# A change to a kernel

A Trainium2 kernel in raw Bass. Each change is traced through the code before it is run; then its result is given, and at the end why.

## The inputs

From the reference program:

~~~python
kernel_name = 'mk_prb_d2_jaxref_r8_b79b87'
~~~

The reference program's inputs, by name, type and shape:

~~~text
L0_attn_x: float32 [2, 2048, 256]
L0_attn_norm1_w: float32 [256]
L0_attn_wq: float32 [256, 128]
L0_attn_wk: float32 [256, 128]
L0_attn_wv: float32 [256, 256]
L0_attn_gk_w1: float32 [256, 16]
L0_attn_gk_w2: float32 [16, 128]
L0_attn_gk_b: float32 [128]
L0_attn_wg: float32 [256, 256]
L0_attn_gnorm_w: float32 [32]
L0_attn_wo: float32 [256, 256]
L0_attn_ffn_norm_w: float32 [256]
L0_attn_w_gate: float32 [256, 704]
L0_attn_w_up: float32 [256, 704]
L0_attn_w_down: float32 [704, 256]
L0_ffn_gate_w: float32 [14, 256]
L0_ffn_cls_w: float32 [14, 256]
L0_ffn_extra_scale: float32 [14]
L0_ffn_extra_bias: float32 [14]
L0_ffn_wg: float32 [14, 176, 256]
L0_ffn_wu: float32 [14, 176, 256]
L0_ffn_wd: float32 [14, 256, 176]
L0_ffn_sg: float32 [352, 256]
L0_ffn_su: float32 [352, 256]
L0_ffn_sd: float32 [256, 352]
L1_attn_norm_w: float32 [256]
L1_attn_in_proj_w: float32 [6448, 256]
L1_attn_conv_w: float32 [3072, 4]
L1_attn_conv_b: float32 [3072]
L1_attn_dt_bias: float32 [48]
L1_attn_A_log: float32 [48]
L1_attn_D_param: float32 [48]
L1_attn_inner_norm_w: float32 [3072]
L1_attn_out_proj_w: float32 [256, 3072]
L1_attn_conv_state: float32 [1, 3072, 3]
L1_attn_ssm_state: float32 [1, 48, 128, 64]
L1_ffn_router_w: float32 [256, 16]
L1_ffn_gate_w: float32 [16, 256, 96]
L1_ffn_up_w: float32 [16, 256, 96]
L1_ffn_down_w: float32 [16, 96, 256]
~~~

## The kernel

This version passes the check below. Parts that the changes do not touch are left out, as marked.

~~~python
from contextlib import ExitStack
import concourse.bass as bass
from concourse import mybir
F32 = mybir.dt.float32
F32R = mybir.dt.float32r
U32 = mybir.dt.uint32
I32 = mybir.dt.int32
ACT = mybir.ActivationFunctionType
ALU = mybir.AluOpType
AX = mybir.AxisListType
P = 128
B, T, D = 2, 2048, 256
KD = D // P
TS = 512
NS = T // TS
NJ = TS // P
# ... lines 17 to 22 left out
NB, NB1 = 80, 48
HM, PH, NST = 48, 64, 128
DI = HM * PH
NCT = DI // P
NR = 4
MLP_W = 2 * KD * P + D
MP_IN, MP_OUT = 2 * KD * P, D
# ... lines 30 to 34 left out
XW = D + XTRA
FIRST_ROW = max(NB, B * NB1) * P
OUT_ROWS = FIRST_ROW + 2 * B * T
# ... lines 38 to 70 left out
def program(nc, xT, table, gla_w, gla_wo, wbc, moe0, ffn0, moe1, mamba, a_dram, outT):
    ctx = ExitStack()
    with ctx:
        pool = [ctx.enter_context(nc.semaphore(f"sig{i}")) for i in range(118)]
        assert [s.num for s in pool] == list(range(pool[0].num, pool[0].num + len(pool)))
        def sb(name, shape, dt=F32, where=ctx):
            return where.enter_context(nc.sbuf_tensor(name, shape, dt))
        bank = ctx.enter_context(nc.psum_tensor("bank", [P, 8, TS], F32))
        tab = sb("tab", [P, TABLE_W])
        def col(name):
            a, b = _cols[name]
            return tab[:, a:b]
        def colk(name, k=KD):
            return col(name).rearrange("p (k c) -> p k c", k=k)
        ident = col("ident")
        swdge = {n: ctx.enter_context(nc.semaphore(n)) for n in
                 [f"group{r}" for r in range(4)] + [f"put{r}" for r in range(4)] + [f"home{a}{r}" for a in range(2) for r in range(4)] +
                 ["vec", "ordered0", "ordered1"] + [f"sent{b}{r}" for b in range(B) for r in range(4)]}
        down_drams = (nc.dram_tensor("down0_scratch", (2, IN0 // 2, E0, D), F32, kind="Internal").ap(),
                      nc.dram_tensor("down1_scratch", (IN1, NE, D), F32, kind="Internal").ap())
        vec_dram = nc.dram_tensor("vec_scratch", (P, NCT, 12), F32, kind="Internal").ap()
# ... lines 92 to 99 left out
        wi_dram = nc.dram_tensor("ssm_wi_split", (NCT, P, 2 * MP_IN), F32, kind="Internal").ap()
        wo_dram = nc.dram_tensor("ssm_wo_split", (NCT, P, 2 * MP_OUT), F32, kind="Internal").ap()
        a_drams = (a_dram, nc.dram_tensor("a_scratch1", (HM, T), F32, kind="Internal").ap())
        ea_drams = tuple(nc.dram_tensor(f"ea_scratch{b}", (HM, T), F32, kind="Internal").ap() for b in range(B))
        dec_dram = nc.dram_tensor("dec_scratch", (B * NS * HM * NJ,), F32, kind="Internal").ap()
        f_dram = nc.dram_tensor("f_scratch", (B * NS, 2, P, KD, TS), F32, kind="Internal").ap()
        ffn_dram = nc.dram_tensor("ffn_split", (ffn0.shape[0] + -(-SH0 // P), P, 2 * MLP_W), F32, kind="Internal").ap()
        acc_dram = nc.dram_tensor("acc_scratch", (B, P, KD, T), F32, kind="Internal").ap()
# ... lines 108 to 111 left out
        out1_dram = nc.dram_tensor("expert1_scratch", (OUT_ROWS, D), F32, kind="Internal").ap()
# ... lines 113 to 120 left out
        st = {n: sb(n, shape) for n, shape in (
            ("b_tok", [P, B * T // P, NST]),
            ("c_feat", [P, B * T]),
            ("cb", [P, B * T // P, P]),
            ("a_tok", [P, B * T // P, HM]),
            ("w_tok", [P, B * T // P, HM]))}
        with ExitStack() as own:
            disp1 = {n: sb("disp1_" + n, shape, dt, own) for n, shape, dt in (
                ("place", [P, 2, B * T // P], U32), ("expert", [P, B * NB1], I32), ("of_block", [P, B * NB1], F32))}
            x_all = sb("x_all", [P, B * T // P, XW], F32, own)
# ... lines 131 to 137 stand in the diff
    def eg(a):
        return a.rearrange("p (e g) -> p e g", e=E)
# ... lines 140 to 153 left out
    dve.tensor_tensor(below, upto, total, ALU.subtract).then_inc(p, 1)
    dve.tensor_scalar(parts.unsqueeze(2), eg(upto)[:, :, NG - 1:NG], 1.0 / P, (P - 0.5) / P, ALU.mult, ALU.add).then_inc(p, 1)
    made(8)
    dve.tensor_tensor(eg(sel), parts.unsqueeze(2).broadcast_to([P, E, NG]),
                      numbers[:, 1, 0:NG].unsqueeze(1).broadcast_to([P, E, NG]), ALU.is_ge).then_inc(p, 1)
    made(9)
    dve.tensor_reduce(blocks.unsqueeze(2), eg(sel), AX.X, ALU.add).then_inc(p, 1)
# ... lines 161 to 163 left out
    dve.tensor_tensor(first, upto_b, blocks, ALU.subtract).then_inc(p, 1)
    for i in range(2):
        dve.tensor_tensor(past[i], numbers[:, 1, i * HB:(i + 1) * HB].unsqueeze(2).broadcast_to([P, HB, E]),
                          upto_b.unsqueeze(1).broadcast_to([P, HB, E]), ALU.is_gt).then_inc(p, 1)
# ... lines 168 to 196 left out
def layer0(nc, pool, bank, xT, gla_w, gla_wo, ffn0, m_dram, ffn_dram, wi_dram, wo_dram, acc_dram, moe0, moe1, down_drams, rows_dram,
           sorted_dram, disp, swdge, col, colk):
    G = B * NS
# ... lines 200 to 202 left out
    NG = G * NJ
    MLP, RF = MLP_W, 3
    with ExitStack() as own:
        def sb(name, shape, dt=F32):
            return own.enter_context(nc.sbuf_tensor("l0_" + name, shape, dt))
# ... lines 208 to 219 left out
        ph = Phase(nc, pool)
# ... lines 221 to 266 left out
        RX = 4
# ... lines 268 to 273 left out
        x_tok = xo[:].rearrange("p k t -> p (k t)").rearrange("p (j d) -> p j d", d=D)
# ... lines 275 to 281 left out
        ph = Phase(nc, pool)
# ... lines 283 to 285 left out
        def done(eng, name, g, per=1):
            if g >= 0:
                eng.wait_ge(ph[name], (g + 1) * per)
        def has(g):
            return 0 <= g < G
# ... lines 291 to 296 left out
        def at(g):
            return g // NS, slice(g % NS * TS, (g % NS + 1) * TS)
# ... lines 299 to 312 left out
        with nc.Block(no_gpsimd_drain=True) as block:
            @block.sync
            def _(sp):
                def fetch(n):
                    done(sp, "low", n - 1)
                    if n < NF:
                        sp.dma_start(s_raw[:, 0:MLP], ffn0[n]).then_inc(ph["s_raw"], 16)
                    elif n < NT:
                        parts = parts_of(n - NF)
                        R = len(parts)
                        tiles = moe0[parts[0]:parts[0] + R]
                        for q in range(2 * KD):
                            sp.dma_start(s_raw[:, q * P:q * P + R * 16].rearrange("p (r c) -> p r c", r=R),
                                         tiles[:, :, q * P + 8 * E0:(q + 1) * P].rearrange("r p c -> p r c")).then_inc(ph["s_raw"], 16)
                        for r in range(R):
                            sp.dma_start(s_raw[r * 16:r * 16 + 16, 2 * KD * P:MLP],
                                         tiles[r, 8 * E0:P, 2 * KD * P:MLP]).then_inc(ph["s_raw"], 16)
                        if R < 8:
                            w = P - R * 16
                            sp.dma_start(s_raw[:, 0:2 * KD * P].rearrange("p (q c) -> p q c", q=2 * KD)[:, :, R * 16:P],
                                         zeros[:, 0:2 * KD * w].rearrange("p (q c) -> p q c", q=2 * KD)).then_inc(ph["s_raw"], 16)
                            sp.dma_start(s_raw[R * 16:P, 2 * KD * P:MLP], zeros[R * 16:P, 0:D]).then_inc(ph["s_raw"], 16)
                    else:
                        sp.dma_start(s_raw[:], m_dram[n - NT, :, 0:MP_CS]).then_inc(ph["s_raw"], 16)
                def keep(n):
                    if n is None:
                        return
                    done(sp, "low", n)
                    if n + 1 < SPLITS:
                        fetch(n + 1)
                    if n < NT:
                        sp.dma_start(ffn_dram[n], s_out[:].bitcast(F32)).then_inc(ph["s_kept"], 16)
                    else:
                        parts = s_out[:].bitcast(F32).rearrange("p (h c) -> p h c", h=2)
                        sp.dma_start(wi_dram[n - NT].rearrange("p (h c) -> p h c", h=2), parts[:, :, 0:MP_IN]).then_inc(ph["s_kept"], 16)
                        sp.dma_start(wo_dram[n - NT].rearrange("p (h c) -> p h c", h=2), parts[:, :, MP_IN:MLP]).then_inc(ph["s_kept"], 16)
# ... lines 349 to 367 left out
                def kept_sum(g):
                    bb, ts = at(g)
# ... lines 370 to 384 left out
                for k in BEATS:
# ... lines 386 to 394 left out
                    if has(a + 1) and a >= 0:
                        bb, ts = at(a + 1)
# ... lines 397 to 419 left out
                bb, ts = at(G - 1)
# ... lines 421 to 645 left out
            def _(act):
# ... lines 647 to 649 left out
                def turned(c):
# ... lines 651 to 988 left out
                    dve.tensor_tensor_scan(cum[:], col("scan64"), g_m[:], 0.0, ALU.mult, ALU.add).then_inc(ph["cum"], 1)
# ... lines 990 to 1035 left out
                    dve.tensor_tensor(base[:, c % 3], bank[:, 0:2, :], base[:, c % 3], ALU.add).then_inc(ph["acc"], 1)
# ... lines 1037 to 1109 left out
def experts(nc, pool, bank, moe0, down_dram, sorted_dram, sorted1_dram, out_dram, disp, swdge, col):
# ... lines 1111 to 1113 left out
    with ExitStack() as own:
        def sb(name, shape, dt=F32, where=own):
            return where.enter_context(nc.sbuf_tensor("ex_" + name, shape, dt))
# ... lines 1117 to 1162 left out
        with ExitStack() as blocks:
            RX, RO, RH = 4, 4, 8
# ... lines 1165 to 1173 left out
            XT, UG, HT, OUT = 0, 2, 4, 6
            ph = Phase(nc, pool)
            def done(eng, name, n):
                if n >= 0:
                    eng.wait_ge(ph[name], n + 1)
            def has(n):
                return 0 <= n < NB
# ... lines 1181 to 1331 left out
def front(nc, pool, bank, wbc, acc_dram, rows_out, sorted_dram, f_dram, a_drams, ea_drams, dec_dram, home, disp1, swdge,
          st, x_all, col, colk):
    G = B * NS
    NG = NS * NJ
    with ExitStack() as own:
        def sb(name, shape, dt=F32):
            return own.enter_context(nc.sbuf_tensor("fr_" + name, shape, dt))
        w_hi, w_lo = sb("bc_hi", [P, KD, D], F32R), sb("bc_lo", [P, KD, D], F32R)
        neg_a, small = sb("neg_a", [HM, 2]), sb("small", [P, 1])
        RA = 3
        acc = sb("acc", [P, RA, KD, TS])
        ring = sb("ring", [P, 2, NJ, 2, D])
# ... lines 1344 to 1356 left out
        ph = Phase(nc, pool)
        def done(eng, name, g, per=1):
            if g >= 0:
                eng.wait_ge(ph[name], (g + 1) * per)
        def has(g):
            return 0 <= g < G
        def at(g):
            return g // NS, slice(g % NS * TS, (g % NS + 1) * TS)
# ... lines 1365 to 1374 left out
        with nc.Block(no_gpsimd_drain=True) as block:
            @block.sync
            def _(sp):
                def fetch(g):
                    bb, ts = at(g)
                    if g >= RA:
                        sp.wait_ge(ph[f"kept{g % RA}"], g // RA * 16)
                    sp.dma_start(acc[:, g % RA], acc_dram[bb, :, :, ts]).then_inc(ph[f"acc{g % RA}"], 16)
                def expert_rows(g):
                    done(sp, "turned", g - 2)
                    sp.dma_start(ring[:, g % 2].rearrange("p j c d -> p j (c d)"),
                                 rows_out[FIRST_ROW + 2 * g * TS:FIRST_ROW + 2 * (g + 1) * TS].rearrange("(j p c) d -> p j (c d)", p=P, c=2))\
                        .then_inc(ph[f"in{g % 2}"], 16)
# ... lines 1388 to 1391 left out
                for k in BEATS:
# ... lines 1393 to 1397 left out
                    if has(b):
                        bb, ts = at(b)
# ... lines 1400 to 1404 left out
                    if has(c):
                        bb, ts = at(c)
# ... lines 1407 to 1416 left out
            def _(pe):
                def rows_turned(a):
                    done(pe, "x_tok", a - 3)
                    pe.wait_ge(ph[f"in{a % 2}"], (a // 2 + 1) * 16)
                    for j in range(NJ):
                        for k in range(KD):
                            for c in range(2):
                                i = pe.matmul(bank[:, k, j * P:(j + 1) * P], ring[:, a % 2, j, c, k * P:(k + 1) * P], col("ident"),
                                              start=c == 0, stop=c == 1)
                    i.then_inc(ph["turned"], 1)
# ... lines 1427 to 1603 left out
            def _(dve):
# ... lines 1605 to 1611 left out
                for k in BEATS:
# ... lines 1613 to 1657 left out
                        dve.tensor_tensor(dt, lnu, d, ALU.add).then_inc(ph["sp"], 1)
# ... lines 1659 to 1674 left out
                        dve.tensor_tensor_scan(a_log, col("scan128")[0:HM], adt, 0.0, ALU.mult, ALU.add).then_inc(ph["a"], 1)
# ... lines 1676 to 1711 left out
                    bb = routed(k + 1)
# ... lines 1713 to 1727 left out
def experts1(nc, pool, bank, moe1, down_dram, sorted_dram, rows_out, acc_dram, disp1, partition, swdge, x_all, col):
    G = B * NS
    NI = moe1.shape[0]
    GU, HH, Q = 2 * IN1, IN1, 8
    N = B * NB1
    NG = NS * NJ
# ... lines 1734 to 1740 left out
    with ExitStack() as own:
        def sb(name, shape, dt=F32, where=own):
            return where.enter_context(nc.sbuf_tensor("ey_" + name, shape, dt))
# ... lines 1744 to 1746 left out
        with ExitStack() as setup:
# ... lines 1748 to 1760 left out
            with nc.Block(no_gpsimd_drain=True) as block:
# ... lines 1762 to 1787 left out
                def _(dve):
                    for i in range(NI):
# ... lines 1790 to 1795 left out
                        for k in range(KD):
                            dve.tensor_tensor(columns(gu_lo, i, k), tile_of(i, k), columns(gu_hi, i, k).bitcast(F32), ALU.subtract)
            ph.clear()
        RX, RO, RH = 4, 4, 8
# ... lines 1800 to 1802 left out
        x_hi, x_lo = sb("x_hi", [P, 2, KD, P], F32R), sb("x_lo", [P, 2, KD, P], F32R)
# ... lines 1804 to 1811 stand in the diff
            if n >= 0:
                eng.wait_ge(ph[name], (n + 1) * per)
        def has(n):
# ... lines 1815 to 1853 stand in the diff
                    if has(n):
                        if n == NB1:
                            sent(sp, 1)
# ... lines 1857 to 1877 stand in the diff
                def turn(n):
                    pe.wait_ge(ph[f"x{n % RX}"], (n // RX + 1) * 16)
                    done(pe, "x_lo", n - 2)
                    for k in range(KD):
                        i = pe.transpose(bank[:, IN + n % 2, k * P:(k + 1) * P], x[:, n % RX, k * P:(k + 1) * P], col("ident"))
# ... lines 1883 to 1895 left out
                def turn_hidden(n):
                    done(pe, "h", n)
                    done(pe, "h_lo", n - 1)
                    pe.transpose(bank[0:HH, HT, 0:P], h[:, n % 2, :], col("ident")).then_inc(ph["ht"], 1)
                def down(n):
# ... lines 1901 to 1905 left out
                    w, v = (t[:, bass.ds(e, 1), :].rearrange("p o d -> p (o d)") for t in (wd_hi, wd_lo))
# ... lines 1907 to 1920 stand in the diff
                        turn(k + 2)
                    if has(k):
                        gate_up(k)
                    if has(k + 1) and (k + 1) % EL == 0:
                        n = min(EL, N - k - 1)
# ... lines 1926 to 1929 left out
                    if has(k - 1):
# ... lines 1931 to 1940 stand in the diff
                    done(act, "xt", n)
# ... lines 1942 to 1952 left out
                def out(n):
                    done(act, "out", n)
                    done(act, "weight", n)
                    if n >= RO:
                        act.wait_ge(swdge[f"home1{n % RO}"], (n // RO) * 16)
                    act.activation(y[:, n % RO], bank[:, OUT, 0:D], ACT.Copy, scale=weight[:, n % RH, :]).then_inc(ph["y"], 1)
# ... lines 1959 to 1968 left out
            def _(pl):
                for n in range(N):
# ... lines 1971 to 1973 left out
                    pl.indirect_dma_start(rows_out[:], bass.IndirectOffsetOnAxis(ap=home[:, n % RH, :], axis=0),
                                          y[:, n % RO], None).then_inc(swdge[f"home1{n % RO}"], 16)
                sent(pl, 0)
                sent(pl, 1)
                for r in range(RO):
                    pl.wait_ge(swdge[f"home1{r}"], N // RO * 16)
            @block.vector
            def _(dve):
                def low(n):
                    done(dve, "x_hi", n)
                    dve.tensor_tensor(x_lo[:, n % 2].rearrange("p k t -> p (k t)"), bank[:, IN + n % 2, 0:D],
                                      x_hi[:, n % 2].rearrange("p k t -> p (k t)").bitcast(F32), ALU.subtract).then_inc(ph["x_lo"], 1)
# ... lines 1986 to 1992 left out
                def hidden_low(n):
                    done(dve, "h_hi", n)
                    dve.scalar_tensor_tensor(h_lo[:, n % 2], bank[0:HH, HT, 0:P], 0.5, h_hi[:, n % 2].bitcast(F32),
                                             ALU.mult, ALU.subtract).then_inc(ph["h_lo"], 1)
                def choice(n):
                    done(dve, "y", n - RH)
                    if n >= RH:
                        dve.wait_ge(swdge[f"home1{n % RO}"], (n // RO - 1) * 16)
                    own_expert(dve, ph, x[:, n % RX, D:XW], disp1["of_block"][:, n:n + 1], mine, spot, n % RH)
                def weigh(n):
                    done(dve, "spot", n)
# ... lines 2004 to 2013 stand in the diff
                        choice(k + 2)
                    if has(k):
                        gated(k)
                    if has(k - 1):
# ... lines 2018 to 2027 stand in the diff
    t["gate"] = sb(tag + "gate", [P, NJ, E0])
    t["m"] = sb(tag + "m", [P, NJ, 4])
    t["top"] = sb(tag + "top", [P, NJ, 8])
# ... lines 2031 to 2037 stand in the diff
        b_tok, c_feat, cb, a_tok, w_tok = (st[n] for n in ("b_tok", "c_feat", "cb", "a_tok", "w_tok"))
        G = B * NS
        N, R, HALF = G * NCT, 3, NCT // 2
# ... lines 2041 to 2050 left out
        part = sb("part", [P, 2, NJ - 1, P])
# ... lines 2052 to 2054 left out
        x_tok, xd = sb("x_tok", [P, NJ, P]), sb("xd", [P, NJ, P])
# ... lines 2056 to 2058 left out
        yz = sb("yz", [P, 2, TS])
        y_hi, y_lo = sb("y_hi", [P, TS], F32R), sb("y_lo", [P, TS], F32R)
        y2, yr = sb("y2", [P, TS]), sb("yr", [P, TS])
# ... lines 2062 to 2067 stand in the diff
                eng.wait_ge(ph[name], (g + 1) * per)
        def landed(eng, name, g, per=16):
            eng.wait_ge(ph[f"{name}{g % R}"], (g // R + 1) * per)
        def has(g):
            return 0 <= g < N
        def step(s):
            return slice(s % NS * TS, (s % NS + 1) * TS)
        def chunk(j):
# ... lines 2076 to 2081 stand in the diff
            @block.sync
            def _(sp):
                def weights_in(g):
                    done(sp, "zp", g - R)
                    sp.dma_start(wi[:, g % R, :].bitcast(F32), wi_dram[g % NCT]).then_inc(ph[f"wi{g % R}"], 16)
                def log_decay(g):
                    done(sp, "arg", g - R)
                    t, s = g % NCT, g // NCT
                    sp.dma_start(a_wide[:, g % R], a_drams[s // NS][2 * t:2 * t + 2, step(s)].partition_broadcast(P))\
                        .then_inc(ph[f"wide{g % R}"], 16)
                def since_start(g):
                    done(sp, "t1", g - R)
                    t, s = g % NCT, g // NCT
                    for h in range(2):
                        src = ea_drams[s // NS][2 * t + h:2 * t + h + 1, step(s)].rearrange("o t -> (o t)")
                        sp.dma_start(ea[h * PH:(h + 1) * PH, g % R], src.partition_broadcast(PH)).then_inc(ph[f"ea{g % R}"], 16)
                def weights_out(g):
                    done(sp, "out", g - R)
                    sp.dma_start(wo[:, g % R, :].bitcast(F32), wo_dram[g % NCT]).then_inc(ph[f"wo{g % R}"], 16)
                def inputs(s):
                    done(sp, "zp", (s - 1) * NCT - 1)
                    for i in range(2):
                        sp.dma_start(f[:, s % 2, i].bitcast(F32), f_dram[s, i]).then_inc(ph[f"f{s % 2}"], 16)
# ... lines 2105 to 2112 stand in the diff
                    sp.dma_start(outT[s // NS, :, :, step(s)], acc[:]).then_inc(ph["kept"], 16)
                def start():
                    done(sp, "state", (NS - 1) * NCT - 1, NJ)
                    done(sp, "inter", (NS - 1) * NCT - 1)
                    sp.dma_start(chain[:, 0], m_dram[:, :, MP_ST:MP_W].rearrange("t p c -> p t c")).then_inc(ph["init"], 16)
                sp.wait_ge(swdge["vec"], 16)
                sp.dma_start(vec[:], vec_dram).then_inc(ph["vec"], 16)
# ... lines 2120 to 2126 left out
                sp.dma_start(chain[:, 0], m_dram[:, :, MP_ST:MP_W].rearrange("t p c -> p t c")).then_inc(ph["init"], 16)
                for k in range(0, N + 1):
                    if has(k + 2):
                        weights_in(k + 2)
                        log_decay(k + 2)
                    if has(k + 1):
# ... lines 2133 to 2138 stand in the diff
                        decays(s + 1)
                    if t == 8 and 0 < s:
                        keep(s - 1)
# ... lines 2142 to 2145 left out
                keep(G - 1)
                done(sp, "kept", G - 1, 16)
            @block.tensor
            def _(pe):
# ... lines 2150 to 2168 left out
                def update(g):
                    done(pe, "xd", g)
                    done(pe, "state", g - 1, NJ)
                    for j in range(NJ):
                        i = pe.matmul(bank[:, UPD, chunk(j)], b_tok[:, g // NCT * NJ + j, :], xd[:, j, :],
                                      start=True, stop=True)
                    i.then_inc(ph["u"], 1)
                def from_state(g):
                    done(pe, "state", g, NJ)
                    done(pe, "t1", g - 1)
                    for j in range(NJ):
# ... lines 2180 to 2185 stand in the diff
                    landed(pe, "wo", g)
                    if t == 0:
                        done(pe, "evac", s - 1)
                    for m in range(KD):
                        a = m * P
                        i = mm3(pe, bank[:, OUT + m, :], (wo[:, g % R, a:a + P], wo[:, g % R, MP_OUT + a:MP_OUT + a + P]),
                                (y_hi[:], y_lo[:]), t == 0, t == LAST)
                    i.then_inc(ph["out"], 1)
# ... lines 2194 to 2204 stand in the diff
                    for j in range(NJ):
                        i = pe.transpose(bank[:, XT, chunk(j)], xs[:, g % 2, chunk(j)], col("ident"))
                    i.then_inc(ph["xt"], 1)
                for k in BEATS:
# ... lines 2209 to 2214 stand in the diff
                    if has(k - 1):
                        scores(k - 1)
                        update(k - 1)
                    if k - 2 in (0, NS * NCT):
# ... lines 2219 to 2224 stand in the diff
                    if has(k - 4):
                        project_out(k - 4)
# ... lines 2227 to 2229 left out
            def _(act):
                def convolve(g):
# ... lines 2232 to 2234 left out
                    if s < G - 1:
                        act.activation(halo[:, t, :], bank[:, X, TS - 3:TS], ACT.Copy).then_inc(ph["halo"], 1)
# ... lines 2237 to 2251 left out
                    if h:
                        i.then_inc(ph["arg"], 1)
# ... lines 2254 to 2259 stand in the diff
                    done(act, "y2", g - 1)
                    act.activation(ys[:], y[:], ACT.Square).then_inc(ph["ys"], 1)
                def decays(g):
                    done(act, "arg", g)
                    for q in range(2):
                        ts = slice(q * TS // 2, (q + 1) * TS // 2)
                        act.activation(mt[:, :, ts], mt[:, :, ts], ACT.Exp, scale=-1.0).then_inc(ph["ex"], 1)
                def output_high(g):
                    done(act, "yz", g)
                    done(act, "out", g - 1)
                    act.activation(y_hi[:], yz[:, g % 2], ACT.Copy).then_inc(ph["y_hi"], 1)
# ... lines 2271 to 2277 stand in the diff
                    done(act, "evac", s - 1)
                    act.activation(yr[:], bank[:, XT, :], ACT.Ln, bias=col("eps5")).then_inc(ph["yr_ln"], 1)
# ... lines 2280 to 2304 left out
            def _(pl):
                def decayed(g):
                    s = g // NCT
                    done(pl, "intra", g - 1)
                    for q in range(2):
                        done(pl, "ex", g * 2 + q)
# ... lines 2311 to 2324 stand in the diff
                    done(pl, "ys", g - 1)
                    done(pl, "yz", g - 1)
# ... lines 2327 to 2329 left out
                    done(pl, "y_lo", g - 2)
                    pl.tensor_tensor(yz[:, g % 2], y[:], zs[:, g % NS], ALU.mult).then_inc(ph["yz"], 1)
# ... lines 2332 to 2340 left out
                def edge(s, half, i):
                    ts = slice(half * HALF, (half + 1) * HALF)
                    n = 6 * (2 * s + half)
                    src = halo[:, ts, :] if s % NS else vec[:, ts, 8:11]
                    def tap(k, width):
# ... lines 2346 to 2348 left out
                    if i < 3:
                        o = (first, first1, first2)[i]
                        pl.tensor_tensor(o[:, ts, :], src[:, :, i:3], tap(i, 3 - i), ALU.mult).then_inc(ph["edge_op"], 1)
                    else:
                        pl.wait_ge(ph["edge_op"], n + i)
                    if i == 3:
                        pl.tensor_tensor(first[:, ts, 0:2], first[:, ts, 0:2], first1[:, ts, :], ALU.add).then_inc(ph["edge_op"], 1)
                    if i == 4:
                        pl.tensor_tensor(first[:, ts, 0:1], first[:, ts, 0:1], first2[:, ts, :], ALU.add).then_inc(ph["edge_op"], 1)
                    if i == 5:
                        pl.tensor_tensor(first[:, ts, :], first[:, ts, :], tap(4, 3), ALU.add).then_inc(ph["edge_op"], 1)
# ... lines 2360 to 2363 left out
                    edge(0, i // 6, i % 6)
# ... lines 2365 to 2371 stand in the diff
                    s, t = k // NCT, k % NCT
                    if 0 <= t - HALF - 1 < 6 and s + 1 < G:
# ... lines 2374 to 2377 left out
            def _(dve):
                def convolve(g):
# ... lines 2380 to 2382 left out
                    dve.scalar_tensor_tensor(cv[:, 0:3], bank[:, X, 0:3], taps[:, t, 3:4], first[:, t, :],
                                             ALU.mult, ALU.add).then_inc(ph["tap"], 1)
                    for k in range(NR - 1):
                        if k:
                            dve.wait_ge(ph["tap"], g * NR + k + 1)
                        a = NR - 1 - k
                        dve.scalar_tensor_tensor(cv[:, a:TS], bank[:, X, 0:TS - a], taps[:, t, k:k + 1], cv[:, a:TS],
                                                 ALU.mult, ALU.add).then_inc(ph["tap"], 1)
                def gate(g):
                    done(dve, "tz", g)
                    done(dve, "yz", g - NS)
                    dve.scalar_tensor_tensor(zs[:, g % NS], tz[:], 1.0, bank[:, Z, :], ALU.add, ALU.mult).then_inc(ph["zs"], 1)
                def silu(g):
# ... lines 2396 to 2401 stand in the diff
                    if t == 0:
# ... lines 2403 to 2408 left out
                    for j in range(NJ):
# ... lines 2410 to 2415 left out
                        for h in range(2):
                            hs = slice(h * PH, (h + 1) * PH)
                            d = (2 * t + h) * NJ + j
                            i = dve.scalar_tensor_tensor(after[:, hs], before(g, j)[:, hs], dec[:, s % 2, d:d + 1],
                                                         bank[:, UPD, j * P + h * PH:j * P + (h + 1) * PH], ALU.mult, ALU.add)
# ... lines 2421 to 2426 left out
                def state_part(g):
                    done(dve, "inter", g)
# ... lines 2429 to 2438 stand in the diff
                    o = bank[:, OUT:OUT + KD, :]
                    dve.tensor_tensor(o, o, yr[:].unsqueeze(1).broadcast_to([P, KD, TS]), ALU.mult).then_inc(ph["scaled"], 1)
                    done(dve, "scaled", s)
                    done(dve, "acc", s, 16)
                    dve.tensor_tensor(acc[:], o, acc[:], ALU.add).then_inc(ph["evac"], 1)
                dve.wait_ge(ph["taps"], 1)
                for k in BEATS:
# ... lines 2446 to 2458 stand in the diff
                    if has(k - 2):
                        state_part(k - 2)
        ph.clear()
def kernel(**inputs):
# ... lines 2463 to 2541 left out
    a_dram = nc.dram_tensor("a_scratch", (HM, T), F32, kind="Internal").ap()
# ... lines 2543 to 2547 left out
~~~

## The check

Each version is built for the chip and then run in the instruction-level simulator with its race detector on. The run must end, and the outputs must be finite and agree with the reference within bounds. A version can fail by a data race, a semaphore race, a deadlock, NaN or inf, wrong values, a read of memory that it has not written, or a refusal by the build. The simulator fills memory that was never written with NaN and refuses most reads of bytes that still belong to an earlier tile.

## Change 1, to the kernel above

~~~diff
--- before.py
+++ after.py
@@ -131,7 +131,7 @@
             front(nc, pool, bank, wbc, acc_dram, out_dram, sorted1_dram, f_dram, a_drams, ea_drams, dec_dram, home, disp1, swdge,
                   st, x_all, col, colk)
             experts1(nc, pool, bank, moe1, down_drams[1], sorted1_dram, out1_dram, acc_dram, disp1, home[:, B * T // P:], swdge, x_all, col)
-        ssm(nc, pool, bank, mamba, wi_dram, wo_dram, a_drams, ea_drams, dec_dram, acc_dram, f_dram, outT, st, vec_dram, swdge, col)
+        ssm(nc, pool, bank, mamba, wi_dram, wo_dram, a_drams, ea_drams, dec_dram, acc_dram, out1_dram, f_dram, outT, st, vec_dram, swdge, col)
 def places(dve, p, n0, E, NG, one, pick, comb, ranks, sums, tmp, past, numbers, count, found, base, out):
     def made(n):
         dve.wait_ge(p, n0 + n)
@@ -1804,8 +1804,9 @@
         th, h = sb("th", [P, 2, HH]), sb("h", [P, 2, HH])
         h_hi, h_lo = sb("h_hi", [HH, 2, P], F32R), sb("h_lo", [HH, 2, P], F32R)
         y = sb("y", [P, RO, D])
-        acc = sb("acc", [P, 2, KD, TS])
-        ring = x_all[:, 0:4 * NJ, :].rearrange("p n d -> p (n d)")[:, 0:4 * NJ * D].rearrange("p (a j c d) -> p a j c d", a=2, j=NJ, c=2)
+        RU = 4
+        acc = sb("acc", [P, RU, KD, P])
+        ring = x_all[:, 0:2 * RU + 1, :].rearrange("p n d -> p (n d)")[:, 0:2 * RU * D].rearrange("p (a c d) -> p a c d", a=RU, c=2)
         IN, UG, HT, OUT, SUM = 0, 2, 4, 5, 6
         ph = Phase(nc, pool)
         def done(eng, name, n, per=1):
@@ -1815,39 +1816,31 @@
             return 0 <= n < N
         def rows(n):
             return slice(n * P, (n + 1) * P)
-        def at(g):
-            return g // NS, slice(g % NS * TS, (g % NS + 1) * TS)
-        FIRST, EVERY = NB1 + 12, 8
+        FIRST, EVERY, LEAD = NB1 + 10, 2, 5
         BEATS = range(-2, N + 3)
         def sent(eng, b):
             for r in range(4):
                 eng.wait_ge(swdge[f"sent{b}{r}"], NG // 2 * 16)
-        def slice_of(k):
-            g = (k - FIRST) // EVERY
-            return g if k >= FIRST and (k - FIRST) % EVERY == 0 and g < NS else None
+        def group_of(k):
+            u = (k - FIRST) // EVERY
+            return u if k >= FIRST and (k - FIRST) % EVERY == 0 and u < NG else None
         with nc.Block(no_gpsimd_drain=True) as block:
             @block.sync
             def _(sp):
-                def fetch(g):
-                    bb, ts = at(g)
-                    if g >= 2:
-                        sp.wait_ge(ph[f"kept{g % 2}"], g // 2 * 16)
-                    sp.dma_start(acc[:, g % 2], acc_dram[bb, :, :, ts]).then_inc(ph[f"acc{g % 2}"], 16)
-                def keep(g):
-                    bb, ts = at(g)
-                    done(sp, "sum", g)
-                    sp.dma_start(acc_dram[bb, :, :, ts], acc[:, g % 2]).then_inc(ph[f"kept{g % 2}"], 16)
-                def expert_rows(g):
-                    if g % NS == 0:
-                        last = (g // NS + 1) * NB1
-                        for n in range(last - RO, last):
+                def expert_rows(u):
+                    if u == 0:
+                        for n in range(NB1 - RO, NB1):
                             sp.wait_ge(swdge[f"home1{n % RO}"], (n // RO + 1) * 16)
-                    done(sp, "turned", g - 2)
-                    sp.dma_start(ring[:, g % 2].rearrange("p j c d -> p j (c d)"),
-                                 rows_out[FIRST_ROW + 2 * g * TS:FIRST_ROW + 2 * (g + 1) * TS].rearrange("(j p c) d -> p j (c d)", p=P, c=2))\
-                        .then_inc(ph[f"in{g % 2}"], 16)
-                fetch(0)
-                fetch(1)
+                    done(sp, "turned", u - RU)
+                    a = FIRST_ROW + 2 * u * P
+                    sp.dma_start(ring[:, u % RU], rows_out[a:a + 2 * P].rearrange("(p c) d -> p c d", c=2)).then_inc(ph[f"in{u % RU}"], 16)
+                def fetch(u):
+                    if u >= RU:
+                        sp.wait_ge(ph[f"kept{u % RU}"], u // RU * 16)
+                    sp.dma_start(acc[:, u % RU], acc_dram[0, :, :, u * P:(u + 1) * P]).then_inc(ph[f"acc{u % RU}"], 16)
+                def keep(u):
+                    done(sp, "sum", u)
+                    sp.dma_start(acc_dram[0, :, :, u * P:(u + 1) * P], acc[:, u % RU]).then_inc(ph[f"kept{u % RU}"], 16)
                 sent(sp, 0)
                 for k in range(-2 - RX, N + 3):
                     n = k + 2 + RX
@@ -1857,21 +1850,13 @@
                         done(sp, "xt", n - RX)
                         done(sp, "spot", n - RX)
                         sp.dma_start(x[:, n % RX], sorted_dram[rows(n)]).then_inc(ph[f"x{n % RX}"], 16)
-                    if slice_of(k + EVERY // 2) is not None:
-                        expert_rows(slice_of(k + EVERY // 2))
-                    if slice_of(k - 3) is not None:
-                        g = slice_of(k - 3)
-                        keep(g)
-                        fetch(g + 2)
-                expert_rows(NS)
-                expert_rows(NS + 1)
-                for g in range(NS, G):
-                    keep(g)
-                    if g + 2 < G:
-                        expert_rows(g + 2)
-                        fetch(g + 2)
-                for r in range(2):
-                    sp.wait_ge(ph[f"kept{r}"], G // 2 * 16)
+                    if group_of(k + LEAD) is not None:
+                        expert_rows(group_of(k + LEAD))
+                        fetch(group_of(k + LEAD))
+                    if group_of(k - 3) is not None:
+                        keep(group_of(k - 3))
+                for r in range(RU):
+                    sp.wait_ge(ph[f"kept{r}"], NG // RU * 16)
             @block.tensor
             def _(pe):
                 expert, EL = {}, 4
@@ -1907,14 +1892,11 @@
                     pe.matmul(o, a, w, start=True, stop=False)
                     pe.matmul(o, a, v, start=False, stop=False)
                     pe.matmul(o, b, w, start=False, stop=True).then_inc(ph["out"], 1)
-                def rows_turned(g):
-                    done(pe, "sum", g - 1)
-                    pe.wait_ge(ph[f"in{g % 2}"], (g // 2 + 1) * 16)
-                    for j in range(NJ):
-                        for k in range(KD):
-                            for c in range(2):
-                                i = pe.matmul(bank[:, SUM + k, j * P:(j + 1) * P], ring[:, g % 2, j, c, k * P:(k + 1) * P], col("ident"),
-                                              start=c == 0, stop=c == 1)
+                def rows_turned(u):
+                    done(pe, "pair", u)
+                    done(pe, "sum", u - 2)
+                    for k in range(KD):
+                        i = pe.transpose(bank[:, SUM + u % 2, k * P:(k + 1) * P], ring[:, u % RU, 0, k * P:(k + 1) * P], col("ident"))
                     i.then_inc(ph["turned"], 1)
                 for k in BEATS:
                     if has(k + 2):
@@ -1931,10 +1913,8 @@
                         turn_hidden(k - 1)
                     if has(k - 2):
                         down(k - 2)
-                    if slice_of(k) is not None:
-                        rows_turned(slice_of(k))
-                for g in range(NS, G):
-                    rows_turned(g)
+                    if group_of(k - 1) is not None:
+                        rows_turned(group_of(k - 1))
             @block.scalar
             def _(act):
                 def high(n):
@@ -2004,10 +1984,14 @@
                     own_row(dve, ph, partition, n, spot, home, n % RH)
                     done(dve, "mine", n)
                     dve.tensor_tensor(weight[:, n % RH], mine[:, n % RH, 0:1], mine[:, n % RH, 1:2], ALU.add).then_inc(ph["weight"], 1)
-                def add(g):
-                    dve.wait_ge(ph[f"acc{g % 2}"], (g // 2 + 1) * 16)
-                    done(dve, "turned", g)
-                    dve.tensor_tensor(acc[:, g % 2], bank[:, SUM:SUM + KD, :], acc[:, g % 2], ALU.add).then_inc(ph["sum"], 1)
+                def pair(u):
+                    dve.wait_ge(ph[f"in{u % RU}"], (u // RU + 1) * 16)
+                    dve.tensor_tensor(ring[:, u % RU, 0], ring[:, u % RU, 0], ring[:, u % RU, 1], ALU.add).then_inc(ph["pair"], 1)
+                def add(u):
+                    dve.wait_ge(ph[f"acc{u % RU}"], (u // RU + 1) * 16)
+                    done(dve, "turned", u)
+                    dve.tensor_tensor(acc[:, u % RU], bank[:, SUM + u % 2, 0:D].rearrange("p (k t) -> p k t", k=KD), acc[:, u % RU], ALU.add)\
+                        .then_inc(ph["sum"], 1)
                 for k in BEATS:
                     if has(k + 2):
                         low(k + 2)
@@ -2018,10 +2002,10 @@
                         hidden_low(k - 1)
                     if has(k + 2):
                         weigh(k + 2)
-                    if slice_of(k - 2) is not None:
-                        add(slice_of(k - 2))
-                for g in range(NS, G):
-                    add(g)
+                    if group_of(k) is not None:
+                        pair(group_of(k))
+                    if group_of(k - 2) is not None:
+                        add(group_of(k - 2))
         ph.clear()
 def router_tiles(sb, tag):
     t = {n: sb(tag + n, [P, NJ, NE]) for n in ("lg", "sh", "ex", "pr", "bi", "one")}
@@ -2031,7 +2015,7 @@
     t["idx"] = sb(tag + "idx", [P, NJ, 8], U32)
     t["idf"] = sb(tag + "idf", [P, NJ, 8])
     return t
-def ssm(nc, pool, bank, m_dram, wi_dram, wo_dram, a_drams, ea_drams, dec_dram, acc_dram, f_dram, outT, st, vec_dram, swdge, col):
+def ssm(nc, pool, bank, m_dram, wi_dram, wo_dram, a_drams, ea_drams, dec_dram, acc_dram, rows_out, f_dram, outT, st, vec_dram, swdge, col):
     with ExitStack() as own:
         def sb(name, shape, dt=F32):
             return own.enter_context(nc.sbuf_tensor(name, shape, dt))
@@ -2062,6 +2046,9 @@
         f = sb("f", [P, 2, 2, KD, TS], F32R)
         acc = sb("acc", [P, KD, TS])
         X, Z, XT, INTRA, INTER, UPD, OUT = 1, 0, 2, 3, 4, 5, 6
+        K0, NU = 6, NS * NJ
+        row = col("scan64").rearrange("p (a d) -> p a d", a=2)
+        part_acc = col("scan128").rearrange("p (a k t) -> p a k t", a=2, k=KD)
         ph = Phase(nc, pool)
         def done(eng, name, g, per=1):
             if g >= 0:
@@ -2076,6 +2063,8 @@
             return slice(j * P, (j + 1) * P)
         def before(g, j):
             return part[:, g % 2, j - 1, :] if j else chain[:, (g // NCT) % 2, g % NCT, :]
+        def piece(k):
+            return k - K0 if 0 <= k - K0 < 2 * NU else None
         BEATS = range(N + 6)
         LAST = NCT - 1
         with nc.Block(no_gpsimd_drain=True) as block:
@@ -2105,8 +2094,24 @@
                 def decays(s):
                     done(sp, "state", (s - 1) * NCT - 1, NJ)
                     sp.dma_start(dec[:, s % 2], dec_dram[s * HM * NJ:(s + 1) * HM * NJ].partition_broadcast(P))                        .then_inc(ph[f"dec{s % 2}"], 16)
+                def expert_row(i):
+                    u, c = i // 2, i % 2
+                    ts = slice(u * P, (u + 1) * P)
+                    a = FIRST_ROW + 2 * (T + u * P)
+                    done(sp, "row_turned", i - 2)
+                    sp.dma_start(row[:, i % 2], rows_out[a:a + 2 * P].rearrange("(p c) d -> p c d", c=2)[:, c, :]).then_inc(ph[f"row{i % 2}"], 16)
+                    if c == 0:
+                        if u >= 2:
+                            sp.wait_ge(ph[f"part_kept{u % 2}"], u // 2 * 16)
+                        sp.dma_start(part_acc[:, u % 2], acc_dram[1, :, :, ts]).then_inc(ph[f"part{u % 2}"], 16)
+                def keep_part(u):
+                    done(sp, "row_added", 2 * u + 1)
+                    sp.dma_start(acc_dram[1, :, :, u * P:(u + 1) * P], part_acc[:, u % 2]).then_inc(ph[f"part_kept{u % 2}"], 16)
                 def sums(s):
                     done(sp, "kept", s - 1, 16)
+                    if s == NS:
+                        for r in range(2):
+                            sp.wait_ge(ph[f"part_kept{r}"], NU // 2 * 16)
                     sp.dma_start(acc[:], acc_dram[s // NS, :, :, step(s)]).then_inc(ph["acc"], 16)
                 def keep(s):
                     done(sp, "evac", s)
@@ -2133,6 +2138,10 @@
                         since_start(k + 1)
                     if has(k - 1):
                         weights_out(k - 1)
+                    if piece(k - 2) is not None and piece(k - 2) % 2:
+                        keep_part(piece(k - 2) // 2)
+                    if piece(k + 1) is not None:
+                        expert_row(piece(k + 1))
                     s, t = k // NCT, k % NCT
                     if t == 4 and s + 1 < G:
                         inputs(s + 1)
@@ -2180,6 +2189,13 @@
                         a = g // NCT * TS + j * P
                         i = pe.matmul(bank[:, INTER, chunk(j)], before(g, j), c_feat[:, a:a + P], start=True, stop=True)
                     i.then_inc(ph["inter"], 1)
+                def row_turned(k):
+                    i = piece(k)
+                    pe.wait_ge(ph[f"row{i % 2}"], (i // 2 + 1) * 16)
+                    done(pe, "tap", k, NR)
+                    for h in range(KD):
+                        o = pe.transpose(bank[:, X, h * P:(h + 1) * P], row[:, i % 2, h * P:(h + 1) * P], col("ident"))
+                    o.then_inc(ph["row_turned"], 1)
                 def project_out(g):
                     t, s = g % NCT, g // NCT
                     done(pe, "y_lo", g)
@@ -2194,11 +2210,13 @@
                 def mean_square(s):
                     done(pe, "y2", s * NCT + LAST)
                     done(pe, "x_tok", min(s * NCT + LAST + 3, N - 1))
+                    done(pe, "xd", min(s * NCT + LAST + 3, N - 1))
                     done(pe, "xs", min(s * NCT + LAST + 4, N - 1))
                     pe.matmul(bank[:, XT, :], col("mean_di"), y2[:], start=True, stop=True).then_inc(ph["yms"], 1)
                 def turn(g):
                     done(pe, "xs", g)
                     done(pe, "x_tok", g - 1)
+                    done(pe, "xd", g - 1)
                     s, t = g // NCT, g % NCT
                     if t >= 3:
                         done(pe, "yr_ln", s - 1)
@@ -2209,6 +2227,8 @@
                     if has(k):
                         landed(pe, "wi", k)
                         done(pe, "tap", k - 1, NR)
+                        if piece(k - 1) is not None:
+                            done(pe, "row_added", piece(k - 1))
                         project(k, X, 1, "xp")
                         done(pe, "zs", k - 1)
                         project(k, Z, 0, "zp")
@@ -2219,6 +2239,8 @@
                         pe.wait_ge(ph["init"], 16 * (k // (NS * NCT) + 1))
                     if has(k - 2):
                         from_state(k - 2)
+                    if piece(k) is not None:
+                        row_turned(k)
                     e = k - 4
                     if has(e) and e % NCT == LAST:
                         mean_square(e // NCT)
@@ -2254,6 +2276,7 @@
                 def tanh(g):
                     done(act, "tap", g, NR)
                     done(act, "x_tok", g - 1)
+                    done(act, "xd", g - 1)
                     act.activation(bank[:, XT, :], cv[:], ACT.Tanh).then_inc(ph["th"], 1)
                 def square(g):
                     done(act, "y", g)
@@ -2271,7 +2294,6 @@
                 def tokens(g):
                     done(act, "xt", g)
                     done(act, "intra", g - 1)
-                    done(act, "xd", g - 1)
                     act.activation(x_tok[:].rearrange("p j c -> p (j c)"), bank[:, XT, :], ACT.Copy).then_inc(ph["x_tok"], 1)
                 def inverse_norm(s):
                     done(act, "yms", s)
@@ -2311,14 +2333,10 @@
                         js, ts = slice(s * NJ + q * 2, s * NJ + q * 2 + 2), slice(q * TS // 2, (q + 1) * TS // 2)
                         pl.tensor_tensor(mm[:, :, ts], mt[:, :, ts], cb[:, js, :].rearrange("p j t -> p (j t)")
                                          .unsqueeze(1).broadcast_to([P, 2, TS // 2]), ALU.mult).then_inc(ph["mm"], 1)
-                def to_end(g):
-                    s, t = g // NCT, g % NCT
-                    done(pl, "x_tok", g)
-                    done(pl, "u", g - 1)
-                    pl.tensor_tensor(xd[:].rearrange("p j (h c) -> p j h c", h=2),
-                                     x_tok[:].rearrange("p j (h c) -> p j h c", h=2),
-                                     w_tok[:, s * NJ:(s + 1) * NJ, 2 * t:2 * t + 2].unsqueeze(3)
-                                     .broadcast_to([P, NJ, 2, PH]), ALU.mult).then_inc(ph["xd"], 1)
+                def output_low(g):
+                    done(pl, "y_hi", g)
+                    done(pl, "out", g - 1)
+                    pl.tensor_tensor(y_lo[:], yz[:, g % 2], y_hi[:].bitcast(F32), ALU.subtract).then_inc(ph["y_lo"], 1)
                 def outputs(g):
                     done(pl, "t2", g)
                     done(pl, "t1", g)
@@ -2365,7 +2383,8 @@
                 for k in BEATS:
                     if has(k - 1):
                         decayed(k - 1)
-                        to_end(k - 1)
+                    if has(k - 4):
+                        output_low(k - 4)
                     if has(k - 3):
                         outputs(k - 3)
                         squares(k - 3)
@@ -2396,6 +2415,14 @@
                     done(dve, "th", g)
                     done(dve, "t2", g - 2)
                     dve.scalar_tensor_tensor(xs[:, g % 2], bank[:, XT, :], 1.0, cv[:], ALU.add, ALU.mult).then_inc(ph["xs"], 1)
+                def row_added(i):
+                    u = i // 2
+                    if i % 2 == 0:
+                        dve.wait_ge(ph[f"part{u % 2}"], (u // 2 + 1) * 16)
+                    done(dve, "row_turned", i)
+                    done(dve, "row_added", i - 1)
+                    dve.tensor_tensor(part_acc[:, u % 2], bank[:, X, 0:D].rearrange("p (k t) -> p k t", k=KD), part_acc[:, u % 2], ALU.add)\
+                        .then_inc(ph["row_added"], 1)
                 def scan(g):
                     s, t = g // NCT, g % NCT
                     done(dve, "u", g)
@@ -2429,10 +2456,14 @@
                     landed(dve, "ea", g, 32)
                     done(dve, "y", g - 1)
                     dve.tensor_tensor(t1[:], bank[:, INTER, :], ea[:, g % R], ALU.mult).then_inc(ph["t1"], 1)
-                def output_low(g):
-                    done(dve, "y_hi", g)
-                    done(dve, "out", g - 1)
-                    dve.tensor_tensor(y_lo[:], yz[:, g % 2], y_hi[:].bitcast(F32), ALU.subtract).then_inc(ph["y_lo"], 1)
+                def to_end(g):
+                    s, t = g // NCT, g % NCT
+                    done(dve, "x_tok", g)
+                    done(dve, "u", g - 1)
+                    dve.tensor_tensor(xd[:].rearrange("p j (h c) -> p j h c", h=2),
+                                      bank[:, XT, :].rearrange("p (j h c) -> p j h c", j=NJ, h=2),
+                                      w_tok[:, s * NJ:(s + 1) * NJ, 2 * t:2 * t + 2].unsqueeze(3)
+                                      .broadcast_to([P, NJ, 2, PH]), ALU.mult).then_inc(ph["xd"], 1)
                 def evacuate(s):
                     done(dve, "out", s * NCT + LAST)
                     done(dve, "yr", s)
@@ -2446,13 +2477,14 @@
                     e = k - 5
                     if has(e) and e % NCT == LAST:
                         evacuate(e // NCT)
+                    if has(k - 1):
+                        to_end(k - 1)
                     if has(k):
                         convolve(k)
-                    if has(k - 4):
-                        output_low(k - 4)
-                    if has(k):
                         gate(k)
                         silu(k)
+                    if piece(k) is not None:
+                        row_added(piece(k))
                     if has(k - 1):
                         scan(k - 1)
                         own_tokens(k - 1)
~~~

### Trace

1. The diff, hunk by hunk.
- The caller passes `out1_dram` to `ssm`.
- experts1 buffers: `acc` becomes [P, 4, KD, P], and `ring` becomes [P, 4, 2, D] over the first 9 rows of `x_all`.
- experts1 schedule: `FIRST` = 58, `EVERY` = 2, `LEAD` = 5; `slice_of` becomes `group_of`.
- experts1 SP: `expert_rows`, `fetch`, `keep` work per 128-token group u; semaphores `in`, `acc`, `kept` are each indexed u%4. The tail for batch 1 is removed.
- experts1 PE: `rows_turned` transposes slot 0 into bank 6 + u%2.
- experts1 DVE: new `pair`, and `add` per group.
- ssm signature, constants, `row` over scan64, `part_acc` over scan128, and `piece`.
- ssm SP: `expert_row`, `keep_part`, and a wait in `sums` on `part_kept`.
- ssm PE: `row_turned` into bank X; extra waits on `xd` and `row_added`.
- ssm ACT: the `xd` wait moves from `tokens` to `tanh`.
- ssm GpSimd and DVE: `to_end` and `output_low` exchange engines; DVE gains `row_added`.

2. Shapes and ranges in experts1. NG = 4*4 = 16, so u runs 0..15 and `group_of` is non-None at 58, 60, ..., 88. N = 96. `pair(15)` is at beat 88, `rows_turned(15)` at 89, `add(15)` at 90, `keep(15)` at SP k = 91; all lie below 99. Rows are FIRST_ROW + 256u up to FIRST_ROW + 4096, which is batch 0's 2*T rows. `ring` needs 8*256 = 2048 words; nine rows of XW = D + XTRA hold at least 2304. `acc` shrinks from 2048 to 1024 words per partition. These close.

3. Is `ring` still being read by the sends from `x_all`? SP runs `sent(sp, 0)` before the loop, waiting for NG//2*16 on each of four semaphores. Rows 0..8 belong to batch 0's 16 rows, so that wait covers them.

4. Are the expert rows landed before u = 0 reads them? SP at k = 53 waits for n = 44..47 on `home1{n%4}` at (n//4+1)*16 = 192. ACT's `out(48)` waits `home10` >= 192 before refilling y, so the 13th increment cannot fill in for the 12th. The Trainium skill (DMA: Bandwidth & Descriptors) says that only the full increment means landed, and that DMAs in flight sharing one semaphore can fill each other's count; this spacing avoids that. SP has by then issued x loads for n up to 59, enough for `out(47)`. Closed.

5. Data path for u = 0. SP issues both DMAs at k = 53. DVE `pair(0)` at beat 58 waits `in0` >= 16 and writes slot 0. PE at beat 59 waits `pair` >= 1, transposes into bank 6 and increments `turned`. DVE at beat 60 runs `pair(1)`, which needs only `in1`, then `add(0)`, which waits `acc0` >= 16 and `turned` >= 1. Group 1 uses bank 7. Group 2 waits `sum` >= 1 before bank 6 is reused. The `turned` wait of `expert_rows(4)` also covers the `pair` read of slot 1, since the transpose followed `pair`. No race here.

6. The SP order around slot reuse. Does `keep(u)` precede `fetch(u + 4)` in the queue? The loop reads `if group_of(k + LEAD) is not None:` `expert_rows(...)`, `fetch(...)`, and only afterwards `if group_of(k - 3) is not None:` `keep(...)`.
- k = 53: group_of(58) = 0, so rows and fetch of 0.
- k = 55, 57, 59: groups 1, 2, 3; `fetch` has no kept wait because u < 4. group_of(k-3) takes 52, 54, 56 and gives None.
- k = 61: group_of(66) = (66-58)//2 = 4. `expert_rows(4)` waits `turned` >= 1. Then `fetch(4)` waits `ph["kept0"]` >= 4//4*16 = 16.
- Also at k = 61: group_of(58) = 0, so `keep(0)` is issued, but after `fetch(4)` in SP's program.

7. Can anything else raise `kept0`? The sole increment is `.then_inc(ph[f"kept{u % RU}"], 16)` inside `keep`. The calls with u%4 = 0 are u = 0, 4, 8, 12, at SP k = 61, 69, 77, 85, all behind the wait. No `keep` at all has been issued before k = 61. The new phase is obtained by `ph = Phase(nc, pool)` after `ph.clear()`, and the old code's use of the same count pattern needs it to begin at zero. SP is one in-order stream, so the wait is never met. LEAD + 3 = 8 equals RU*EVERY, so the two calls fall on the same trip with the wrong one first.

8. Does the `turned` wait before it pass? `rows_turned(0)` on PE needs `pair(0)` and x loads through n = 61 at beat 59. SP has loaded n = 67 by k = 61. It passes, and SP then stops in `fetch(4)`. The others run on until x runs out past n = 67, or until `pair(4)` needs `in0` = 32, which `expert_rows(4)` did issue. At beat 68 `pair(5)` waits `in1` >= 32, never issued. PE and ACT starve after that, and the block never ends.

9. The analogous ring in ssm. K0 = 6, NU = 16, pieces 0..31. `expert_row(i)` is issued at k = 5+i; for i = 2u that is 5+2u. `keep_part(v)` is issued at k = 9+2v. For u = v+2 both fall at k = 9+2v, but there `keep_part` stands before `expert_row`, so the wait on `part_kept` follows its increment. `sums(NS)` waits 8*16 = 128 per parity, matching eight keeps. Closed.

10. ssm PSUM and order. `row_turned` writes bank X after `tap` (k+1)*4, and `project(k+1, X)` waits `row_added`. The ACT read of X for `halo` is ordered by lines left out, so it is not judged. `to_end` reads bank XT as its single PSUM tensor input after `x_tok`; `turn` and `tanh` both wait `xd` of g-1, and `mean_square` waits it as well. DVE issues `to_end(k-1)` ahead of `convolve(k)`, and PE's `update(k-1)` needs exactly that, so no cycle appears. `output_low` on GpSimd touches only `yz`, `y_hi` and `y_lo`, all SBUF, so the rule against PSUM there is kept.

11. Views of the table. `row` needs 2*256 = 512 columns, and scan64 spans `g_m`, a TS-wide scan, as far as the printed use shows. `part_acc` is 2*2*128 = 512 of scan128. The last printed uses of both are in layer0 and front, before ssm. The semaphore total in `Phase` cannot be formed from the printed lines.

12. Weighing. The one certain fault is SP waiting in `fetch(4)` for `kept0`, whose first increment belongs to the later `keep(0)` in the same stream. It holds on every schedule and comes before ssm is reached; no earlier race was found. The forecast is that the kernel hangs in `experts1`.

Verdict before the run: it deadlocks (chance of passing: 2 in 100).

### Result

The version deadlocked.

~~~text
DeadlockException: Deadlock detected!
simulate(): machine quiescent with 6 timeline(s) still parked — deadlock:
  Core 0: SP waits for an instruction of its own.
  Core 0: SP is stuck at I-18273 (DMACopy, kernel.py:1840): sig15 (Sem115) is 0 and must be >= 16. SP I-18275 (DMACopy, kernel.py:1843) would add 16, but comes 1 instruction after this wait, on the same engine; 67 more instructions would add to it.
  Core 0: DVE is stuck at I-25780 (TensorTensor, kernel.py:1964): sig28 (Sem128) is 68 and must be >= 69. ACT I-23783 (Activation, kernel.py:1923) would add 1, but comes 1 instruction after I-23782, where ACT is stuck; 59 more instructions would add to it.
  Core 0: PE is stuck at I-21485 (EventSemaphore, just before kernel.py:1867): sig0 (Sem100) is 272 and must be >= 288. SP I-18278 (DMACopy, kernel.py:1852) would add 16, but comes 3 instructions after I-18273, where SP is stuck; 7 more instructions would add to it.
  Core 0: PL is stuck at I-24500 (RegisterMove, just before kernel.py:1954): sig26 (Sem126) is 64 and must be >= 65. ACT I-23793 (Activation, kernel.py:1938) would add 1, but comes 7 instructions after I-23782, where ACT is stuck; 39 more instructions would add to it.
  Core 0: ACT is stuck at I-23782 (EventSemaphore, just before kernel.py:1923): sig4 (Sem104) is 68 and must be >= 69. PE I-21487 (Matmult, kernel.py:1867) would add 1, but comes 2 instructions after I-21485, where PE is stuck; 91 more instructions would add to it.
~~~

## Trying a fix

Step 6 found the fault: SP, stuck in `fetch(4)` at kernel.py:1840, needs sig15 (`kept0`) at 16, which I-18275 of `keep(0)` adds one instruction later on the same engine. Issuing `keep` before the two loads supplies it; step 9's order already does.

~~~diff
--- before.py
+++ after.py
@@ -1851,9 +1851,9 @@
                         done(sp, "spot", n - RX)
                         sp.dma_start(x[:, n % RX], sorted_dram[rows(n)]).then_inc(ph[f"x{n % RX}"], 16)
+                    if group_of(k - 3) is not None:
+                        keep(group_of(k - 3))
                     if group_of(k + LEAD) is not None:
                         expert_rows(group_of(k + LEAD))
                         fetch(group_of(k + LEAD))
-                    if group_of(k - 3) is not None:
-                        keep(group_of(k - 3))
                 for r in range(RU):
                     sp.wait_ge(ph[f"kept{r}"], NG // RU * 16)
~~~

At k = 61 `keep(0)` now waits for `sum` of beat 60, whose x loads SP has already issued, so its store can raise `kept0` before `fetch(4)` waits. Later groups repeat this with 16 more per round, and the closing wait for 64 matches four stores per slot. No space or semaphore is added. The remaining risk is `ssm`, which the hang hid: its reuse of bank X, the exchanged engines and unprinted waits. Its printed order looks sound, so passing is likely. Chance of passing: 84 in 100.

The patched version passed the check.

The patched version passed, so the order of `keep` and `fetch` was the fault and no other failure appears in the check; it was not run on a chip. The swap cures it, with every wait kept. It adds one order that the fault did not call for: `expert_rows(u + 4)` needs only `turned` of group u, but now also stands behind `keep(u)`, which waits for `sum`.

## Why change 1 failed

The deciding rule comes from code and message: a wait cannot be met by a later instruction of its own stream. The Trainium skill (DMA: Bandwidth & Descriptors) says a DMA's semaphore wait is held on the issuing sequencer. Before the change, `keep(g)` stood directly ahead of `fetch(g + 2)` in one branch, so the store that the wait needed was already issued. A chip would hang too; not run.

The trace in hindsight. The forecast of a hang in `experts1` was right; steps 6 and 7 decided it. Step 8 is false in "At beat 68 `pair(5)` waits `in1` >= 32": DVE never gets there. It parks at beat 66 in `low(68)`, ahead even of `pair(4)`. "PE and ACT starve after that" has the order wrong too: PE stops first, in `turn(68)` for lack of x, and ACT and DVE stop behind it. The same step's count of x through n = 67 agrees with the place where PE stops. Step 11 rested on left-out table widths ("as far as the printed use shows"), and step 10 left the `halo` order open. The deadlock run does not settle the `halo` order; the patched version holds the same ssm lines and passed, which settles both for the check only.

To carry over. When a ring's prefetch and its write-back are issued from one in-order queue, and the prefetch waits for the write-back, compute the trips on which `fetch(u + slots)` and `keep(u)` fall. The write-back must come first: on an earlier trip, or, if the trip is the same, earlier in the code.
